# A change to a kernel

A Trainium2 kernel in Tile for eight cores. Each change is traced through the code before it is run; then its result is given, and at the end why.

## The inputs

From the reference program:

~~~python
kernel_name = 'mk_macaron_d1_jaxref_r4_7e7b45'
_drawn_inputs = setup_float32
def setup_float32(seed: int=0):
    np.random.seed(seed)
    _w = jnp.asarray
    def _L0_attn_setup():
        import jax, jax.numpy as jnp
        import numpy as np
        DT = 0.01
        DAMP_MIN = 0.0005
        BATCH, SEQ, D_IN, N_STATE = (16, 512, 256, 128)
        key = jax.random.key(0)
        k1, k2, k3, k4, k5 = jax.random.split(key, 5)
        u = jax.random.normal(k1, (BATCH, SEQ, D_IN), jnp.float32)
        A_real = jnp.minimum(jax.random.normal(k2, (N_STATE,), jnp.float32) * 0.1 - DAMP_MIN, -DAMP_MIN)
        A_imag = jax.random.normal(k3, (N_STATE,), jnp.float32)
        B = jax.random.normal(k4, (N_STATE, D_IN), jnp.float32) * 0.02
        C = jax.random.normal(k5, (D_IN, N_STATE), jnp.float32) * 0.02
        return {'u': u, 'A_real': A_real, 'A_imag': A_imag, 'B': B, 'C': C}
    _L0_attn_in = _L0_attn_setup()
    def _L0_ffn_setup():
        import jax, jax.numpy as jnp
        import numpy as np
        B, S, D, E, F = (2, 512, 256, 8, 1024)
        key = jax.random.key(0)
        ks = jax.random.split(key, 4)
        return {'hidden_states': jax.random.normal(ks[0], (B, S, D), dtype=jnp.float32), 'Wr': jax.random.normal(ks[1], (D, E), dtype=jnp.float32) * (1.0 / np.sqrt(D)), 'W1': jax.random.normal(ks[2], (E, D, F), dtype=jnp.float32) * (1.0 / np.sqrt(D)), 'b1': jnp.zeros((E, F), dtype=jnp.float32), 'W2': jax.random.normal(ks[3], (E, F, D), dtype=jnp.float32) * (1.0 / np.sqrt(F)), 'b2': jnp.zeros((E, D), dtype=jnp.float32)}
    _L0_ffn_in = _L0_ffn_setup()
    _d = {'L0_attn_u': _L0_attn_in['u'], 'L0_attn_A_real': _L0_attn_in['A_real'], 'L0_attn_A_imag': _L0_attn_in['A_imag'], 'L0_attn_B': _L0_attn_in['B'], 'L0_attn_C': _L0_attn_in['C'], 'L0_ffn_Wr': _L0_ffn_in['Wr'], 'L0_ffn_W1': _L0_ffn_in['W1'], 'L0_ffn_b1': _L0_ffn_in['b1'], 'L0_ffn_W2': _L0_ffn_in['W2'], 'L0_ffn_b2': _L0_ffn_in['b2']}
    _x0 = _d['L0_attn_u']
    _d['L0_attn_u'] = jax.random.normal(jax.random.fold_in(jax.random.key(0), 1), (1, 4096, 256), dtype=_x0.dtype)
    del _x0
    return _d
def setup_float32(seed=0):
    import zlib
    import numpy as np
    out = dict(_drawn_inputs(seed))
    spreads = {'L0_ffn_b1': (0.0, 0.279), 'L0_ffn_b2': (0.0, 0.1)}
    factors = {}
    for name, (base, spread) in spreads.items():
        noise = np.random.default_rng([zlib.crc32(name.encode()), seed]).standard_normal(out[name].shape)
        drawn = base * np.exp(spread * noise) if base else spread * noise
        out[name] = jnp.asarray(drawn.astype(out[name].dtype))
    for name, factor in factors.items():
        out[name] = (out[name] * factor).astype(out[name].dtype)
    return out
def setup_inputs():
    return {k: jnp.asarray(v).astype(jnp.bfloat16) for k, v in setup_float32(0).items()}
~~~

## The kernel

This version passes the check below.

~~~python
import math
from concourse import mybir
import concourse.bass as bass
from concourse.libnrt import PhysicalAddress, get_dma_mask_from_physical, logical_to_physical_core_id
F32 = mybir.dt.float32
BF16 = mybir.dt.bfloat16
F16 = mybir.dt.float16
ALU = mybir.AluOpType
ACTF = mybir.ActivationFunctionType
AX = mybir.AxisListType
E = 8
CAP = 64
BIG = 1024.0
def input_shard_spec():
    return {"L0_attn_u": (None, ("core_a", "core_b", "hbm"), None)}
class K:
    def __init__(self, tc, ins, outs, const, work, psum):
        self.tc, self.nc, self.ins, self.outs = tc, tc.nc, ins, outs
        self.c, self.w, self.ps = const, work, psum
    def bank(self, name, shape=None, dtype=F32, tag="h"):
        shape = shape or [128, 512]
        return self.ps.tile(shape, dtype, name=name, tag=tag)
    def loads(self):
        nc, c, ins = self.nc, self.c, self.ins
        self.x = c.tile([128, 4, 256], BF16, name="x")
        nc.sync.dma_start(out=self.x[:], in_=ins["L0_attn_u"][0].rearrange("(p j) d -> p j d", j=4))
        self.wr = c.tile([128, 2, 8], BF16, name="wr")
        nc.scalar.dma_start(out=self.wr[:], in_=ins["L0_ffn_Wr"].rearrange("(k p) e -> p k e", p=128))
        self.bmat = c.tile([128, 256], BF16, name="bmat")
        self.cmat = c.tile([128, 2, 128], BF16, name="cmat")
        self.b1r = c.tile([64, 128], BF16, name="b1r")
        self.ari = c.tile([128, 2], BF16, name="ari")
        nc.scalar.dma_start(out=self.ari[:, 0:1], in_=ins["L0_attn_A_real"].rearrange("(n o) -> n o", o=1))
        nc.scalar.dma_start(out=self.ari[:, 1:2], in_=ins["L0_attn_A_imag"].rearrange("(n o) -> n o", o=1))
        nc.scalar.dma_start(out=self.b1r[:], in_=ins["L0_ffn_b1"].rearrange("e (k p) -> (e k) p", p=128))
        self.w1 = c.tile([128, 8, 2, 1024], BF16, name="w1")
        self.w2 = c.tile([128, 8, 8, 256], BF16, name="w2")
        self.b2 = c.tile([8, 256], BF16, name="b2")
        nc.scalar.dma_start(out=self.b2[:], in_=ins["L0_ffn_b2"][:, :])
        for e in range(E):
            nc.sync.dma_start(out=self.w1[:, e], in_=ins["L0_ffn_W1"][e].rearrange("(k p) f -> p k f", p=128))
            nc.sync.dma_start(out=self.w2[:, e], in_=ins["L0_ffn_W2"][e].rearrange("(k p) d -> p k d", p=128))
            if e == 3:
                nc.scalar.dma_start(out=self.bmat[:], in_=ins["L0_attn_B"][:, :])
                nc.scalar.dma_start(out=self.cmat[:], in_=ins["L0_attn_C"].rearrange("(k p) n -> p k n", p=128))
    def consts(self):
        nc, c = self.nc, self.c
        warm = c.tile([128, 1], F32, name="warm")
        nc.vector.memset(warm[:], 0.0)
        nc.scalar.activation(out=warm[:], in_=warm[:], func=ACTF.Gelu)
        self.ident = c.tile([128, 128], BF16, name="ident")
        nc.gpsimd.memset(self.ident[:], 1.0)
        nc.gpsimd.affine_select(out=self.ident[:], in_=self.ident[:], compare_op=ALU.is_equal, fill=0.0,
                                base=0, pattern=[[-1, 128]], channel_multiplier=1)
        self.ltri = c.tile([128, 128], BF16, name="ltri")
        nc.gpsimd.memset(self.ltri[:], 1.0)
        nc.gpsimd.affine_select(out=self.ltri[:], in_=self.ltri[:], compare_op=ALU.is_gt, fill=0.0,
                                base=0, pattern=[[1, 128]], channel_multiplier=-1)
        self.ones = c.tile([128, 128], BF16, name="ones")
        nc.vector.memset(self.ones[:], 1.0)
        self.ones16 = c.tile([128, 64], F16, name="ones16")
        nc.vector.memset(self.ones16[:], 1.0)
        self.ident16 = c.tile([128, 128], F16, name="ident16")
        nc.vector.tensor_copy(out=self.ident16[:], in_=self.ident[:])
        self.iota = c.tile([128, 512], F16, name="iota")
        nc.gpsimd.iota(self.iota[:], pattern=[[256, 8], [1, 64]], base=0, channel_multiplier=0,
                       allow_small_or_imprecise_dtypes=True)
        self.e256 = c.tile([1, 4, 8], BF16, name="e256")
        nc.gpsimd.iota(self.e256[:], pattern=[[0, 4], [256, 8]], base=0, channel_multiplier=0,
                       allow_small_or_imprecise_dtypes=True)
        self.rev = c.tile([128, 8], F32, name="rev")
        nc.gpsimd.iota(self.rev[:], pattern=[[-1, 8]], base=8, channel_multiplier=0,
                       allow_small_or_imprecise_dtypes=True)
        self.ptsc = c.tile([128, 8], F32, name="ptsc")
        for s in range(2):
            nc.gpsimd.iota(self.ptsc[64 * s:64 * s + 64, :], pattern=[[256, 8]], base=0, channel_multiplier=1,
                           allow_small_or_imprecise_dtypes=True)
        self.mhalf = c.tile([128, 4], F32, name="mhalf")
        nc.gpsimd.memset(self.mhalf[:], -0.5)
        sps = self.bank("sps", [128, 8], tag="m")
        for k in range(2):
            nc.tensor.matmul(sps[:], lhsT=self.ones[:], rhs=self.wr[:, k, :], start=(k == 0), stop=(k == 1))
        ssum = c.tile([128, 8], F32, name="ssum")
        nc.vector.tensor_scalar(out=ssum[:], in0=sps[:], scalar1=-1.0 / 256, scalar2=None, op0=ALU.mult)
        self.wrc = c.tile([128, 2, 10], F32, name="wrc")
        nc.vector.memset(self.wrc[:, :, 8], -1.0 / 256)
        nc.vector.memset(self.wrc[:, :, 9], -1.0 / 4096)
        nc.vector.tensor_tensor(out=self.wrc[:, :, 0:8], in0=self.wr[:], in1=ssum[:].unsqueeze(1).to_broadcast([128, 2, 8]), op=ALU.add)
        self.wrh = c.tile([128, 2, 2, 10], BF16, name="wrh")
        nc.vector.tensor_copy(out=self.wrh[:, 0], in_=self.wrc[:])
        nc.vector.tensor_tensor(out=self.wrh[:, 1], in0=self.wrc[:], in1=self.wrh[:, 0], op=ALU.subtract)
    def consts2(self):
        nc, c = self.nc, self.c
        bps = self.bank("bps", [128, 64], BF16, tag="m")
        nc.tensor.transpose(bps[:], self.b1r[:], self.ident[0:64, 0:64])
        self.b1 = c.tile([128, 8, 8], F32, name="b1")
        nc.vector.tensor_copy(out=self.b1[:].rearrange("p e k -> p (e k)"), in_=bps[:])
    def consts3(self):
        nc, c = self.nc, self.c
        self.bt = c.tile([128, 2, 128], BF16, name="bt")
        self.ct = c.tile([128, 266], BF16, name="ct")
        tp = self.bank("tpb", [128, 2, 2, 128], BF16, tag="m")
        for k in range(2):
            nc.tensor.transpose(tp[:, 0, k], self.bmat[:, k * 128:(k + 1) * 128], self.ident[:])
            nc.tensor.transpose(tp[:, 1, k], self.cmat[:, k, :], self.ident[:])
        nc.scalar.copy(out=self.bt[:], in_=tp[:, 0])
        nc.scalar.copy(out=self.ct[:, 0:256].rearrange("p (k d) -> p k d", k=2), in_=tp[:, 1])
    def consts4(self):
        nc = self.nc
        cw = self.bank("cw", [128, 10], tag="m")
        for i in range(4):
            nc.tensor.matmul(cw[:], lhsT=self.cmat[:, i % 2, :], rhs=self.wrh[:, i // 2, i % 2, :], start=(i == 0), stop=(i == 3))
        nc.scalar.copy(out=self.ct[:, 256:266], in_=cw[:])
    def tables(self):
        nc, c = self.nc, self.c
        g = nc.gpsimd
        TT = lambda o, a, b, op: g.tensor_tensor(out=o, in0=a, in1=b, op=op)
        t = lambda n, *w: c.tile([128, *(w or (1,))], F32, name=n)
        cneg1, chalf = t("cneg1"), t("chalf")
        g.memset(cneg1[:], -1.0)
        g.memset(chalf[:], 0.5)
        z = t("z", 2)
        g.tensor_scalar(out=z[:], in0=self.ari[:], scalar1=0.005, scalar2=0.0, op0=ALU.mult, op1=ALU.add)
        zr, zi = z[:, 0:1], z[:, 1:2]
        mp, sq, den, rden = t("mp", 2), t("sq", 2), t("den"), t("rden")
        g.tensor_scalar(out=mp[:, 0:1], in0=zr, scalar1=-1.0, scalar2=1.0, op0=ALU.mult, op1=ALU.add)
        g.tensor_scalar(out=mp[:, 1:2], in0=zr, scalar1=1.0, scalar2=1.0, op0=ALU.mult, op1=ALU.add)
        omz, opz = mp[:, 0:1], mp[:, 1:2]
        TT(sq[:, 0:1], omz, omz, ALU.mult)
        TT(sq[:, 1:2], zi, zi, ALU.mult)
        TT(den[:], sq[:, 0:1], sq[:, 1:2], ALU.add)
        TT(rden[:], den[:], cneg1[:], ALU.pow)
        a, be, tmp = t("a", 2), t("be", 2), t("tmp", 2)
        TT(tmp[:, 0:1], opz, omz, ALU.mult)
        TT(tmp[:, 0:1], tmp[:, 0:1], sq[:, 1:2], ALU.subtract)
        TT(tmp[:, 1:2], zi, zi, ALU.add)
        TT(a[:], tmp[:], rden[:].to_broadcast([128, 2]), ALU.mult)
        TT(be[:, 0:1], omz, rden[:], ALU.mult)
        TT(be[:, 1:2], zi, rden[:], ALU.mult)
        g.tensor_scalar(out=be[:], in0=be[:], scalar1=0.1, scalar2=0.0, op0=ALU.mult, op1=ALU.add)
        self.nbi = t("nbi")
        g.tensor_scalar(out=self.nbi[:], in0=be[:, 1:2], scalar1=-1.0, scalar2=0.0, op0=ALU.mult, op1=ALU.add)
        self.be = be
        a2, r2, self.r, rr = t("a2", 2), t("r2"), t("r"), t("rr")
        TT(a2[:], a[:], a[:], ALU.mult)
        TT(r2[:], a2[:, 0:1], a2[:, 1:2], ALU.add)
        g.tensor_scalar(out=r2[:], in0=r2[:], scalar1=1e-30, scalar2=0.0, op0=ALU.max, op1=ALU.add)
        TT(self.r[:], r2[:], chalf[:], ALU.pow)
        TT(rr[:], self.r[:], cneg1[:], ALU.pow)
        self.a, self.rr = a, rr
    def cmul(self, eng, out, x, p, L, s=""):
        t = lambda n, *w: self.c.tile([128, *w], F32, name=n + s, tag=n + s)
        s1, s2, pm = t("s1", 2, 256), t("s2", 2, 256), t("pm", 2, 1)
        eng.tensor_scalar(out=pm[:, 0], in0=p[:, 1], scalar1=-1.0, scalar2=0.0, op0=ALU.mult, op1=ALU.add)
        eng.tensor_copy(out=pm[:, 1], in_=p[:, 1])
        eng.tensor_tensor(out=s1[:, :, 0:L], in0=x, in1=p[:, 0:1].to_broadcast([128, 2, L]), op=ALU.mult)
        eng.tensor_tensor(out=s2[:, :, 0:L], in0=x[:, ::-1], in1=pm[:].to_broadcast([128, 2, L]), op=ALU.mult)
        eng.tensor_tensor(out=out, in0=s1[:, :, 0:L], in1=s2[:, :, 0:L], op=ALU.add)
    def tables_b(self):
        nc, c = self.nc, self.c
        g = nc.gpsimd
        TT = lambda o, a, b, op: g.tensor_tensor(out=o, in0=a, in1=b, op=op)
        t = lambda n, *w: c.tile([128, *(w or (1,))], F32, name=n)
        self.u, self.rt = t("u", 2, 513), t("rt", 513)
        u, rt = self.u, self.rt
        g.memset(u[:, 0, 0:1], 1.0)
        g.memset(u[:, 1, 0:1], 0.0)
        g.memset(rt[:, 0:1], 1.0)
        TT(u[:, :, 1], self.a[:], self.rr[:].to_broadcast([128, 2]), ALU.mult)
        g.tensor_copy(out=rt[:, 1:2], in_=self.r[:])
        L = 1
        while L < 512:
            lo, hi = slice(1, L + 1), slice(L + 1, 2 * L + 1)
            self.cmul(g, u[:, :, hi], u[:, :, lo], u[:, :, L:L + 1], L)
            TT(rt[:, hi], rt[:, lo], rt[:, L:L + 1].to_broadcast([128, L]), ALU.mult)
            L *= 2
        self.at = c.tile([128, 2, 513], BF16, name="at")
        TT(self.at[:], u[:], rt[:].unsqueeze(1).to_broadcast([128, 2, 513]), ALU.mult)
    def tables_d(self):
        nc, c = self.nc, self.c
        g = nc.gpsimd
        TT = lambda o, a, b, op: g.tensor_tensor(out=o, in0=a, in1=b, op=op)
        t = lambda n, *w: c.tile([128, *(w or (1,))], F32, name=n)
        u, rt, be = self.u, self.rt, self.be
        cmul = lambda *a: self.cmul(g, *a)
        cr, A0, A1, A2, A4 = t("cr", 2, 16), t("A0", 2, 1), t("A1", 2, 1), t("A2", 2, 1), t("A4", 2, 1)
        g.memset(cr[:], 0.0)
        g.tensor_copy(out=cr[:, :, 7], in_=be[:])
        TT(A0[:, :, 0], u[:, :, 256], rt[:, 256:257].to_broadcast([128, 2]), ALU.mult)
        cmul(A1[:], A0[:], A0[:], 1)
        cmul(cr[:, :, 6:7], cr[:, :, 7:8], A1[:], 1)
        cmul(A2[:], A1[:], A1[:], 1)
        cmul(cr[:, :, 4:6], cr[:, :, 6:8], A2[:], 2)
        cmul(A4[:], A2[:], A2[:], 1)
        cmul(cr[:, :, 0:4], cr[:, :, 4:8], A4[:], 4)
        sel, seln = t("sel", 2, 8), t("seln", 8)
        g.tensor_copy(out=sel[:], in_=cr[:, :, bass.ds(8 - self.pid, 8)])
        g.tensor_scalar(out=seln[:], in0=sel[:, 1], scalar1=-1.0, scalar2=0.0, op0=ALU.mult, op1=ALU.add)
        self.wa, self.wb = t("wa", 8, 2), t("wb", 8, 2)
        g.tensor_copy(out=self.wa[:, :, 0], in_=sel[:, 0])
        g.tensor_copy(out=self.wa[:, :, 1], in_=seln[:])
        g.tensor_copy(out=self.wb[:, :, 0], in_=seln[:])
        g.tensor_scalar(out=self.wb[:, :, 1], in0=sel[:, 0], scalar1=-1.0, scalar2=0.0, op0=ALU.mult, op1=ALU.add)
    def tables_late(self):
        nc, c = self.nc, self.c
        self.ub = c.tile([128, 2, 512], F32, name="ub")
        self.ubt = c.tile([128, 2, 512], F32, name="ubt")
        ui = self.u[:, 1, 0:512]
        nc.scalar.activation(out=self.ubt[:, 0], in_=ui, func=ACTF.Copy, scale=self.nbi[:])
        nc.scalar.activation(out=self.ubt[:, 1], in_=ui, func=ACTF.Copy, scale=self.be[:, 0:1])
    def tables_ub(self):
        for i in range(2):
            self.nc.vector.scalar_tensor_tensor(out=self.ub[:, i], in0=self.u[:, 0, 0:512], scalar=self.be[:, i:i + 1], in1=self.ubt[:, i],
                                                op0=ALU.mult, op1=ALU.add)
    def tables_rev(self):
        self.atv = self.c.tile([128, 2, 4, 128], BF16, name="atv")
        for i in range(2):
            self.nc.scalar.copy(out=self.atv[:, i], in_=self.at[:, i, 0:512][:, ::-1].rearrange("n (p j) -> n j p", j=4))
    def tables_kt(self):
        nc = self.nc
        self.kt = self.c.tile([128, 2, 4, 128], BF16, name="kt")
        tp = self.bank("tpk", [128, 2, 4, 128], BF16, tag="m")
        for i in range(2):
            for j in range(4):
                nc.tensor.transpose(tp[:, i, j], self.atv[:, i, j], self.ident[:])
        nc.scalar.copy(out=self.kt[:], in_=tp[:])
    def rstd_of(self, var, s, n):
        g = self.nc.gpsimd
        rstd = self.w.tile([128, n], F32, name=f"rstd{s}")
        ve = self.w.tile([128, n], F32, name=f"ve{s}")
        g.tensor_scalar(out=ve[:], in0=var, scalar1=1e-5, scalar2=0.0, op0=ALU.add, op1=ALU.add)
        g.tensor_tensor(out=rstd[:], in0=ve[:], in1=self.mhalf[:, 0:n], op=ALU.pow)
        return rstd
    def xj(self, j):
        return self.acc[j // 2][:, j % 2]
    def add_x(self):
        nc = self.nc
        self.acc = [self.bank(f"acc{h}", [128, 2, 256], tag=f"acc{h}") for h in range(2)]
        for j in range(4):
            nc.tensor.matmul(self.xj(j), lhsT=self.ident[:], rhs=self.x[:, j], start=(j % 2 == 0), stop=False, skip_group_check=True)
    def first_logits(self):
        nc = self.nc
        lps = self.bank("lps1", [128, 4, 10], tag="m")
        xt = self.transpose_tokens(self.x, "r1")
        for j in range(4):
            for i in range(4):
                nc.tensor.matmul(lps[:, j], lhsT=xt[:, i % 2, j], rhs=self.wrh[:, i // 2, i % 2, :], start=(i == 0), stop=(i == 3))
        return lps
    def transpose_tokens(self, x, s):
        nc = self.nc
        xt = self.w.tile([128, 2, 4, 128], BF16, name=f"xt{s}")
        for k in range(2):
            tp = self.bank(f"tx{s}{k}", [128, 4, 128], BF16)
            for j in range(4):
                nc.tensor.transpose(tp[:, j], x[:, j, k * 128:(k + 1) * 128], self.ident[:])
            if k:
                nc.scalar.copy(out=xt[:, k], in_=tp[:])
            else:
                nc.vector.tensor_copy(out=xt[:, k], in_=tp[:])
        return xt
    def ffn(self, lps, s, hook, mid):
        nc, w = self.nc, self.w
        V = nc.vector
        b3 = lambda ap: ap.unsqueeze(2).to_broadcast([128, 4, 8])
        be_ = lambda ap: ap.unsqueeze(1).to_broadcast([128, 4, 8])
        t8 = lambda n, dt=F32: w.tile([128, 4, 8], dt, name=f"{n}{s}")
        t4 = lambda n: w.tile([128, 4], F32, name=f"{n}{s}")
        lg = lps[:, :, 0:8]
        src = self.xj if s == 2 else (lambda j: self.x[:, j])
        nm = w.tile([128, 4, 2], F32, name=f"nm{s}")
        V.tensor_copy(out=nm[:], in_=lps[:, :, 8:10])
        mx = t4("mx")
        V.tensor_reduce(out=mx[:], in_=lg, axis=AX.X, op=ALU.max)
        d, oh = t8("d"), t8("oh", BF16)
        V.tensor_tensor(out=d[:], in0=lg, in1=b3(mx[:]), op=ALU.subtract)
        key, km = t8("key"), t4("km")
        V.scalar_tensor_tensor(out=key[:], in0=d[:], scalar=0.0, in1=be_(self.rev[:]), op0=ALU.is_ge, op1=ALU.mult)
        V.tensor_reduce(out=km[:], in_=key[:], axis=AX.X, op=ALU.max)
        V.tensor_tensor(out=oh[:], in0=key[:], in1=b3(km[:]), op=ALU.is_equal)
        var = w.tile([128, 4, 2], F32, name=f"var{s}")
        junk = w.tile([128, 256], BF16, name=f"junk{s}")
        for j in (2, 3):
            nc.scalar.activation(out=junk[:], in_=src(j), func=ACTF.Square, bias=nm[:, j, 1:2], scale=1.0 / 16, accum_out=var[:, j, 1:2])
        rstd = [None, self.rstd_of(var[:, 2:4, 1], f"f{s}1", 2)]
        st = w.tile([128, 2, 6], F32, name=f"stf{s}")
        for j in range(2):
            V.bn_stats(out=st[:, j], in_=src(j))
            V.bn_aggr(out=var[:, j], in_=st[:, j])
        rstd[0] = self.rstd_of(var[:, 0:2, 1], f"f{s}0", 2)
        mid()
        xc = w.tile([128, 4, 256], BF16, name=f"xc{s}")
        for j in (2, 3, 0, 1):
            nc.scalar.activation(out=xc[:, j], in_=src(j), func=ACTF.Identity, bias=nm[:, j, 0:1])
        pps = self.bank(f"pps{s}", [128, 4, 8], tag="y")
        ohv = oh[:].rearrange("p (s j) e -> p s j e", j=2)
        pv = pps[:].rearrange("p (s j) e -> p s j e", j=2)
        nc.tensor.matmul(pps[:], lhsT=self.ones[0:1, :], rhs=self.e256[:], start=True, stop=False, skip_group_check=True)
        nc.tensor.matmul(pps[:], lhsT=self.ltri[:], rhs=oh[:], start=False, stop=False, skip_group_check=True)
        nc.tensor.matmul(pv[:, :, 1, :], lhsT=self.ones[:], rhs=ohv[:, :, 0, :], start=False, stop=True, skip_group_check=True)
        pe, col = t8("pe"), t4("col")
        V.tensor_tensor(out=pe[:], in0=pps[:], in1=oh[:], op=ALU.mult)
        V.tensor_reduce(out=col[:], in_=pe[:], axis=AX.X, op=ALU.add)
        P = w.tile([128, 4, 512], F16, name=f"P{s}", tag="P")
        xg = w.tile([128, 2, 8, 2, 64], BF16, name=f"xg{s}", tag="xg")
        gps = {}
        for h in (1, 0):
            for j in (2 * h, 2 * h + 1):
                V.tensor_scalar(out=P[:, j], in0=self.iota[:], scalar1=col[:, j:j + 1], scalar2=rstd[h][:, j % 2:j % 2 + 1], op0=ALU.is_equal, op1=ALU.mult)
            for k in range(2):
                gps[h, k] = self.bank(f"gps{s}{h}{k}")
                for j in range(2):
                    nc.tensor.matmul(gps[h, k][:], lhsT=xc[:, 2 * h + j, k * 128:(k + 1) * 128], rhs=P[:, 2 * h + j, :],
                                     start=(j == 0), stop=(j == 1))
        th, num, dn, p05 = t8("th"), t8("num"), t8("dn"), t4("p05")
        for h in range(2):
            V.tensor_tensor(out=th[:, 2 * h:2 * h + 2], in0=d[:, 2 * h:2 * h + 2], in1=rstd[h][:].unsqueeze(2).to_broadcast([128, 2, 8]), op=ALU.mult)
        for h in (1, 0):
            V.tensor_copy(out=xg[:, 0, :, h, :], in_=gps[h, 0][:].rearrange("p (e r) -> p e r", r=64))
            nc.scalar.copy(out=xg[:, 1, :, h, :], in_=gps[h, 1][:].rearrange("p (e r) -> p e r", r=64))
        PT = w.tile([128, 8, 256], BF16, name=f"PT{s}", tag="PT")
        oht = w.tile([8, 4, 128], BF16, name=f"oht{s}")
        ctb = w.tile([128, 2, 256], F16, name=f"ctb{s}")
        nc.scalar.activation(out=th[:], in_=th[:], func=ACTF.Tanh, scale=0.5)
        ctp = self.bank(f"ctp{s}", [128, 2, 2, 128], tag="m")
        dgs = [[w.tile([128, 128], F16, name=f"dg{s}{i}{j}") for j in range(4)] for i in range(2)]
        ohp = t8("ohp", BF16)
        def weights1():
            V.tensor_scalar(out=num[:], in0=th[:], scalar1=1.0, scalar2=None, op0=ALU.add)
            V.tensor_scalar(out=dn[:], in0=th[:], scalar1=-1.0, scalar2=1.0, op0=ALU.mult, op1=ALU.add)
            V.reciprocal(out=dn[:], in_=dn[:])
            V.tensor_tensor(out=num[:], in0=num[:], in1=dn[:], op=ALU.mult)
            V.tensor_reduce(out=p05[:], in_=num[:], axis=AX.X, op=ALU.add)
            V.tensor_scalar(out=p05[:], in0=p05[:], scalar1=2.0, scalar2=None, op0=ALU.mult)
            V.reciprocal(out=p05[:], in_=p05[:])
            V.tensor_tensor(out=ohp[:], in0=oh[:], in1=b3(p05[:]), op=ALU.mult)
        def weights2():
            for i, v in enumerate((col, p05)):
                for j in range(4):
                    V.tensor_scalar(out=dgs[i][j][:], in0=self.ident16[:], scalar1=v[:, j:j + 1], scalar2=None, op0=ALU.mult)
        def weights3():
            for i in range(2):
                for j in range(4):
                    h = j // 2
                    nc.tensor.matmul(ctp[64 * h:64 * h + 64, i, j % 2], lhsT=self.ones16[:], rhs=dgs[i][j][:], start=True, stop=True)
            nc.scalar.copy(out=ctb[:].rearrange("p i t -> p (i t)"), in_=ctp[:].rearrange("p i j t -> p (i j t)"))
        def weights4():
            otp = self.bank(f"otp{s}", [8, 4, 128], BF16, tag="m")
            for j in range(4):
                nc.tensor.transpose(otp[:, j], ohp[:, j], self.ident[:])
            nc.scalar.copy(out=oht[:], in_=otp[:])
        ysb = w.tile([128, 8, 256], BF16, name=f"ysb{s}", tag="ysb")
        hts = {}
        def slots(e):
            V.scalar_tensor_tensor(out=PT[:, e], in0=ctb[:, 0], scalar=self.ptsc[:, e:e + 1], in1=ctb[:, 1], op0=ALU.is_equal, op1=ALU.mult)
        def up(e):
            hb = w.tile([128, 8, 128], BF16, name=f"hb{s}{e}", tag="hb")
            ht = w.tile([128, 8, 128], BF16, name=f"ht{s}{e}", tag="ht")
            hts[e] = ht
            for q in range(2):
                hp = self.bank(f"hp{s}{e}{q}", [128, 4, 128])
                for f in range(4):
                    for k in range(2):
                        ff = 4 * q + f
                        nc.tensor.matmul(hp[:, f], lhsT=self.w1[:, e, k, ff * 128:(ff + 1) * 128],
                                         rhs=xg[:, k, e].rearrange("p s r -> p (s r)"), start=(k == 0), stop=(k == 1))
                V.tensor_tensor(out=hb[:, 4 * q:4 * q + 4], in0=hp[:],
                                in1=self.b1[:, e, 4 * q:4 * q + 4].unsqueeze(2).to_broadcast([128, 4, 128]), op=ALU.add)
                nc.scalar.activation(out=ht[:, 4 * q:4 * q + 4], in_=hb[:, 4 * q:4 * q + 4], func=ACTF.Gelu)
        def down(e):
            ht = hts.pop(e)
            yp = self.bank(f"yp{s}{e}", [128, 256], tag="y")
            for f in range(8):
                nc.tensor.matmul(yp[:], lhsT=ht[:, f], rhs=self.w2[:, e, f], start=(f == 0), stop=(f == 7))
            nc.scalar.copy(out=ysb[:, e], in_=yp[:])
        def back(e, hs):
            for j in range(2):
                for h in hs:
                    nc.tensor.matmul(self.acc[h][:, j], lhsT=PT[64 * h:64 * h + 64, e, j * 128:(j + 1) * 128],
                                     rhs=ysb[64 * h:64 * h + 64, e], start=False, stop=(e == 7), skip_group_check=True)
        todo = {0: weights1, 1: weights2, 2: weights3, 3: weights4}
        for e in range(E):
            up(e)
            if e >= 1:
                down(e - 1)
            if e in todo:
                todo[e]()
            if e == 5:
                for j in range(4):
                    nc.tensor.matmul(self.xj(j), lhsT=oht[:, j], rhs=self.b2[:], start=False, stop=False, skip_group_check=True)
            if e >= 4:
                slots(2 * e - 8)
                slots(2 * e - 7)
            hook(e)
        for e in range(6):
            back(e, (0, 1))
        down(7)
        for h in range(2):
            back(6, (h,))
            back(7, (h,))
    def ssm(self):
        nc, w, tc = self.nc, self.w, self.tc
        V = nc.vector
        xn = w.tile([128, 4, 256], BF16, name="xns")
        st = w.tile([128, 4, 6], F32, name="sts")
        mv = [w.tile([128, 2, 2], F32, name=f"mv{h}") for h in range(2)]
        nmr = [w.tile([128, 2], F32, name=f"nmrs{h}") for h in range(2)]
        rstd = [None, None]
        def stats(j):
            V.bn_stats(out=st[:, j], in_=self.xj(j))
            V.bn_aggr(out=mv[j // 2][:, j % 2], in_=st[:, j])
        def shift(h):
            V.scalar_tensor_tensor(out=nmr[h][:], in0=mv[h][:, :, 0], scalar=-1.0, in1=rstd[h][:], op0=ALU.mult, op1=ALU.mult)
        x1 = w.tile([128, 4, 256], F32, name="x1")
        xhl = w.tile([128, 2, 4, 256], BF16, name="xhl")
        def copies(h):
            nc.scalar.copy(out=x1[:, 2 * h:2 * h + 2], in_=self.acc[h][:])
            nc.scalar.copy(out=xhl[:, 0, 2 * h:2 * h + 2], in_=self.acc[h][:])
        stats(0)
        stats(1)
        copies(1)
        rstd[0] = self.rstd_of(mv[0][:, :, 1], "s0", 2)
        stats(2)
        stats(3)
        copies(0)
        rstd[1] = self.rstd_of(mv[1][:, :, 1], "s1", 2)
        shift(0)
        for j in range(2):
            nc.scalar.activation(out=xn[:, j], in_=self.xj(j), func=ACTF.Identity, bias=nmr[0][:, j:j + 1], scale=rstd[0][:, j:j + 1])
        shift(1)
        for j in range(2):
            V.tensor_scalar(out=xn[:, 2 + j], in0=self.xj(2 + j), scalar1=rstd[1][:, j:j + 1], scalar2=nmr[1][:, j:j + 1], op0=ALU.mult, op1=ALU.add)
        self.tables_ub()
        for h in range(2):
            nc.gpsimd.tensor_tensor(out=xhl[:, 1, 2 * h:2 * h + 2], in0=x1[:, 2 * h:2 * h + 2], in1=xhl[:, 0, 2 * h:2 * h + 2], op=ALU.subtract)
        gp = self.bank("gp", [128, 2, 256], tag="y")
        tx = [self.bank(f"txs{k}", [128, 4, 128], BF16) for k in range(2)]
        for j in range(4):
            for i in range(2):
                nc.tensor.matmul(gp[:, i], lhsT=self.kt[:, i, j], rhs=xn[:, j], start=(j == 0 and i == 0), stop=(j == 3), skip_group_check=True)
            if j < 2:
                for k in range(2):
                    nc.tensor.transpose(tx[k][:, j], xn[:, j, k * 128:(k + 1) * 128], self.ident[:])
        for k in range(2):
            for j in range(2, 4):
                nc.tensor.transpose(tx[k][:, j], xn[:, j, k * 128:(k + 1) * 128], self.ident[:])
        es = w.tile([128, 2], F32, name="es")
        ej = w.tile([128, 256], F32, name="ej")
        for i in range(2):
            V.scalar_tensor_tensor(out=ej[:], in0=gp[:, i], scalar=1.0, in1=self.bmat[:], op0=ALU.mult, op1=ALU.mult,
                                   accum_out=es[:, i:i + 1])
        xt = w.tile([128, 2, 4, 128], BF16, name="xts")
        nc.scalar.copy(out=xt[:, 0], in_=tx[0][:])
        V.tensor_copy(out=xt[:, 1], in_=tx[1][:])
        wps = [self.bank(f"wp{i}", [128, 4, 128]) for i in range(2)]
        for i, k in ((0, 0), (0, 1), (1, 0), (1, 1)):
            wp = wps[1 - i]
            nc.tensor.matmul(wp[:].rearrange("n j p -> n (j p)"), lhsT=self.bt[:, k], rhs=xt[:, k].rearrange("d j p -> d (j p)"),
                             start=(k == 0), stop=(k == 1))
        every = w.tile([128, 8, 2], F32, name="every")
        with tc.collective(replica_groups=[list(range(8))], shared_outs=[every[:]], sems=1) as cc:
            (recv,) = cc.sems
            cc.remote_dma_broadcast_einops(every[:], es[:], remote_sem=recv, repeat="R p f -> S p R f")
            cc.wait_inc(recv, 16, acquire=[every[:]])
        tv = lambda ap: ap.rearrange("n (p j) -> n p j", j=4)
        hc = w.tile([128, 2, 512], BF16, name="hc")
        v = [w.tile([128, 512], F32, name=f"v{i}") for i in range(2)]
        g = [w.tile([128, 512], F32, name=f"g{i}") for i in range(2)]
        wsb = w.tile([128, 4, 128], F32, name="wsb")
        nc.scalar.copy(out=wsb[:], in_=wps[1][:])
        nc.gpsimd.tensor_tensor(out=tv(v[1][:]), in0=wsb[:].rearrange("n j p -> n p j"), in1=tv(self.u[:, 1, 0:512]), op=ALU.mult)
        V.tensor_tensor(out=tv(v[0][:]), in0=wps[0][:].rearrange("n j p -> n p j"), in1=tv(self.u[:, 0, 0:512]), op=ALU.mult)
        for i in range(2):
            V.tensor_tensor_scan(out=g[i][:], data0=self.r[:].to_broadcast([128, 512]), data1=v[i][:], initial=0.0,
                                 op0=ALU.mult, op1=ALU.add)
            V.tensor_tensor(out=hc[:, i], in0=g[i][:], in1=self.ub[:, i], op=ALU.mult)
        xhlt = w.tile([128, 2, 2, 4, 128], BF16, name="xhlt")
        for i in range(2):
            tp = self.bank(f"tx1{i}", [128, 2, 4, 128], BF16)
            for k in range(2):
                for j in range(4):
                    nc.tensor.transpose(tp[:, k, j], xhl[:, i, j, k * 128:(k + 1) * 128], self.ident[:])
            nc.scalar.copy(out=xhlt[:, i], in_=tp[:])
        lps = self.bank("lps2", [128, 4, 10], tag="m")
        for j in range(4):
            for n, (i, q, k) in enumerate((i, q, k) for i, q in ((0, 0), (0, 1), (1, 0)) for k in range(2)):
                nc.tensor.matmul(lps[:, j], lhsT=xhlt[:, i, k, j], rhs=self.wrh[:, q, k], start=(j == 0 and n == 0), stop=False, skip_group_check=True)
        for i in range(2):
            for o, cs in ((lambda j: lps[:, j], slice(256, 266)), (self.xj, slice(0, 256))):
                for j in range(4):
                    nc.tensor.matmul(o(j), lhsT=hc[:, i, j:512:4], rhs=self.ct[:, cs], start=False, stop=False, skip_group_check=True)
        hin = w.tile([128, 2], F32, name="hin")
        hj = w.tile([128, 16], F32, name="hj")
        for i, wt in enumerate((self.wa, self.wb)):
            V.scalar_tensor_tensor(out=hj[:], in0=every[:].rearrange("n c i -> n (c i)"), scalar=1.0,
                                   in1=wt[:].rearrange("n c i -> n (c i)"), op0=ALU.mult, op1=ALU.mult, accum_out=hin[:, i:i + 1])
        cts = w.tile([128, 2, 266], BF16, name="cts")
        V.tensor_scalar(out=cts[:, 0], in0=self.ct[:], scalar1=hin[:, 0:1], scalar2=None, op0=ALU.mult)
        nc.scalar.mul(out=cts[:, 1], in_=self.ct[:], mul=hin[:, 1:2])
        for j in range(4):
            for i in range(2):
                nc.tensor.matmul(lps[:, j], lhsT=self.at[:, i, 1 + j:513:4], rhs=cts[:, i, 256:266], start=False, stop=(i == 1), skip_group_check=True)
        for j in range(4):
            for i in range(2):
                nc.tensor.matmul(self.xj(j), lhsT=self.at[:, i, 1 + j:513:4], rhs=cts[:, i, 0:256], start=False, stop=False, skip_group_check=True)
        return lps
    def finish(self):
        nc, tc = self.nc, self.tc
        res = [self.c.tile([128, 2, 256], BF16, name=f"res{h}") for h in range(2)]
        every = [self.c.tile([128, 8, 512], BF16, name=f"allout{h}") for h in range(2)]
        out = self.outs[0][0].rearrange("(r p h j) d -> h p r (j d)", r=8, p=128, h=2)
        for h in range(2):
            if h:
                nc.vector.tensor_copy(out=res[h][:], in_=self.acc[h][:])
            else:
                nc.scalar.copy(out=res[h][:], in_=self.acc[h][:])
        with tc.collective(replica_groups=[list(range(8))], shared_outs=[e[:] for e in every], sems=2) as cc:
            for arm in tc.SwitchCoreId([mybir.EngineType.Pool], n=128):
                rank = arm.logical % 8
                root = logical_to_physical_core_id(arm.logical - rank, 0, trn_type="TRN2")
                pa = PhysicalAddress.from_phys(root)
                if rank:
                    for h in range(2):
                        cc.remote_dma(every[h][:, rank], res[h][:].rearrange("p j d -> p (j d)"), remote_sem=cc.sems[h],
                                      pid=pa.pnc, routing_id=pa.rid,
                                      dma_engine_mask=get_dma_mask_from_physical(arm.pa.phys, root))
                else:
                    cc.wait_entry_barrier(synchronizes=[e[:] for e in every])
                    incs = sum(bin(get_dma_mask_from_physical(logical_to_physical_core_id(arm.logical + r, 0, trn_type="TRN2"), root)).count("1")
                               for r in range(1, 8))
                    for h in range(2):
                        cc.wait_inc(cc.sems[h], incs, acquire=[every[h][:]])
        with tc.If(self.spid == 0):
            for h in range(2):
                nc.sync.dma_start(out=out[h, :, 0], in_=res[h][:].rearrange("p j d -> p (j d)"))
            for h in range(2):
                nc.sync.dma_start(out=out[h, :, 1:8], in_=every[h][:, 1:8])
def kernel(tc, ins, outs):
    with tc.sbuf_pool(name="const", bufs=1) as const, tc.sbuf_pool(name="work", bufs=1) as work, \
            tc.psum_pool(name="psum", bufs=1) as psum:
        orig = work.tile
        def wtile(shape, dtype, name=None, tag=None):
            return orig(shape, dtype, name=name, tag=tag or name, bufs={"hb": 2, "ht": 3}.get(tag, 1))
        class W: tile = staticmethod(wtile)
        porig = psum.tile
        def ptile(shape, dtype, name=None, tag=None):
            return porig(shape, dtype, name=name, tag=tag, bufs={"h": 4}.get(tag, 1))
        class PS: tile = staticmethod(ptile)
        k = K(tc, ins, outs, const, W, PS)
        k.spid = tc.nc.sync.partition_id()
        k.pid = tc.nc.gpsimd.partition_id()
        k.loads()
        k.consts()
        k.consts2()
        lps = k.first_logits()
        k.add_x()
        ET = mybir.EngineType
        def hook(e):
            if e == 4:
                k.consts3()
            if e == 5:
                k.consts4()
            if e == 6:
                k.tables_rev()
                k.tables_late()
            if e == 7:
                k.tables_kt()
        def mid():
            k.tables_b()
            k.tables_d()
        with tc.manual_schedule(engines={ET.PE, ET.DVE, ET.Activation, ET.Pool}):
            k.tables()
            k.ffn(lps, 1, hook, mid)
            lps = k.ssm()
            k.ffn(lps, 2, lambda e: None, lambda: None)
        k.finish()
~~~

## The check

Each version is built for the chip and then run in the instruction-level simulator with its race detector on. The run must end, and the outputs must be finite and agree with the reference within bounds. A version can fail by a data race, a semaphore race, a deadlock, NaN or inf, wrong values, a read of memory that it has not written, or a refusal by the build. The simulator fills memory that was never written with NaN and refuses most reads of bytes that still belong to an earlier tile. Tile gives a tile its slot at its first write; tiles of one tag take their slots in the order in which the code first writes them, while other ready work may be reordered; a deadlock over slots is found when the kernel is built. The race detector takes semaphore waits and drains, with what follows from them, as order. Queue order serves between TensorE's matmuls and transposes, except in the row-tile case below; on another engine it does not order a compute instruction's write after an earlier compute instruction's read, whatever the distance. It also counts as data races, when nothing orders them, two engines on one PSUM bank and 32-partition quadrant, reads included; two matmuls from different row tiles of one tiling mode into one bank and quadrant; and two Pool instructions in which different Q7 cores both read or both write the same 16 partitions, the cores being counted from each operand's start partition. A wait on an engine's compute instruction covers its earlier compute instructions. Most reads of SBUF or PSUM bytes last written under another tensor's name are refused, padding included.

## Change 1, to the kernel above

~~~diff
--- before.py
+++ after.py
@@ -40,7 +40,7 @@
         for e in range(E):
             nc.sync.dma_start(out=self.w1[:, e], in_=ins["L0_ffn_W1"][e].rearrange("(k p) f -> p k f", p=128))
             nc.sync.dma_start(out=self.w2[:, e], in_=ins["L0_ffn_W2"][e].rearrange("(k p) d -> p k d", p=128))
-            if e == 3:
+            if e == 1:
                 nc.scalar.dma_start(out=self.bmat[:], in_=ins["L0_attn_B"][:, :])
                 nc.scalar.dma_start(out=self.cmat[:], in_=ins["L0_attn_C"].rearrange("(k p) n -> p k n", p=128))
     def consts(self):
@@ -58,6 +58,8 @@
                                 base=0, pattern=[[1, 128]], channel_multiplier=-1)
         self.ones = c.tile([128, 128], BF16, name="ones")
         nc.vector.memset(self.ones[:], 1.0)
+        self.idle = c.tile([128, 512], BF16, name="idle")
+        nc.vector.memset(self.idle[:], 0.0)
         self.ones16 = c.tile([128, 64], F16, name="ones16")
         nc.vector.memset(self.ones16[:], 1.0)
         self.ident16 = c.tile([128, 128], F16, name="ident16")
@@ -89,9 +91,13 @@
         self.wrh = c.tile([128, 2, 2, 10], BF16, name="wrh")
         nc.vector.tensor_copy(out=self.wrh[:, 0], in_=self.wrc[:])
         nc.vector.tensor_tensor(out=self.wrh[:, 1], in0=self.wrc[:], in1=self.wrh[:, 0], op=ALU.subtract)
+    def warm(self, n):
+        for _ in range(n):
+            t = self.bank("idle_out")
+            self.nc.tensor.matmul(t[:], lhsT=self.ones[:], rhs=self.idle[:], start=True, stop=True)
     def consts2(self):
         nc, c = self.nc, self.c
-        bps = self.bank("bps", [128, 64], BF16, tag="m")
+        bps = self.bank("bps", [128, 64], BF16)
         nc.tensor.transpose(bps[:], self.b1r[:], self.ident[0:64, 0:64])
         self.b1 = c.tile([128, 8, 8], F32, name="b1")
         nc.vector.tensor_copy(out=self.b1[:].rearrange("p e k -> p (e k)"), in_=bps[:])
@@ -130,6 +136,14 @@
         TT(sq[:, 1:2], zi, zi, ALU.mult)
         TT(den[:], sq[:, 0:1], sq[:, 1:2], ALU.add)
         TT(rden[:], den[:], cneg1[:], ALU.pow)
+        self.tab = (z, mp, sq, rden, cneg1, chalf)
+    def tables_a(self):
+        nc, c = self.nc, self.c
+        g = nc.gpsimd
+        TT = lambda o, a, b, op: g.tensor_tensor(out=o, in0=a, in1=b, op=op)
+        t = lambda n, *w: c.tile([128, *(w or (1,))], F32, name=n)
+        z, mp, sq, rden, cneg1, chalf = self.tab
+        zi, omz, opz = z[:, 1:2], mp[:, 0:1], mp[:, 1:2]
         a, be, tmp = t("a", 2), t("be", 2), t("tmp", 2)
         TT(tmp[:, 0:1], opz, omz, ALU.mult)
         TT(tmp[:, 0:1], tmp[:, 0:1], sq[:, 1:2], ALU.subtract)
@@ -295,8 +309,10 @@
         ohv = oh[:].rearrange("p (s j) e -> p s j e", j=2)
         pv = pps[:].rearrange("p (s j) e -> p s j e", j=2)
         nc.tensor.matmul(pps[:], lhsT=self.ones[0:1, :], rhs=self.e256[:], start=True, stop=False, skip_group_check=True)
+        self.warm(2 if s == 1 else 0)
         nc.tensor.matmul(pps[:], lhsT=self.ltri[:], rhs=oh[:], start=False, stop=False, skip_group_check=True)
         nc.tensor.matmul(pv[:, :, 1, :], lhsT=self.ones[:], rhs=ohv[:, :, 0, :], start=False, stop=True, skip_group_check=True)
+        self.warm(3)
         pe, col = t8("pe"), t4("col")
         V.tensor_tensor(out=pe[:], in0=pps[:], in1=oh[:], op=ALU.mult)
         V.tensor_reduce(out=col[:], in_=pe[:], axis=AX.X, op=ALU.add)
@@ -377,19 +393,18 @@
                 for h in hs:
                     nc.tensor.matmul(self.acc[h][:, j], lhsT=PT[64 * h:64 * h + 64, e, j * 128:(j + 1) * 128],
                                      rhs=ysb[64 * h:64 * h + 64, e], start=False, stop=(e == 7), skip_group_check=True)
-        todo = {0: weights1, 1: weights2, 2: weights3, 3: weights4}
+        todo = {2: weights1, 3: weights2, 4: weights3, 5: weights4}
         for e in range(E):
             up(e)
             if e >= 1:
                 down(e - 1)
             if e in todo:
                 todo[e]()
-            if e == 5:
+            if e == 6:
                 for j in range(4):
                     nc.tensor.matmul(self.xj(j), lhsT=oht[:, j], rhs=self.b2[:], start=False, stop=False, skip_group_check=True)
-            if e >= 4:
-                slots(2 * e - 8)
-                slots(2 * e - 7)
+            for q in {5: (0, 1), 6: (2, 3, 4), 7: (5, 6, 7)}.get(e, ()):
+                slots(q)
             hook(e)
         for e in range(6):
             back(e, (0, 1))
@@ -412,45 +427,43 @@
             V.scalar_tensor_tensor(out=nmr[h][:], in0=mv[h][:, :, 0], scalar=-1.0, in1=rstd[h][:], op0=ALU.mult, op1=ALU.mult)
         x1 = w.tile([128, 4, 256], F32, name="x1")
         xhl = w.tile([128, 2, 4, 256], BF16, name="xhl")
-        def copies(h):
-            nc.scalar.copy(out=x1[:, 2 * h:2 * h + 2], in_=self.acc[h][:])
-            nc.scalar.copy(out=xhl[:, 0, 2 * h:2 * h + 2], in_=self.acc[h][:])
-        stats(0)
-        stats(1)
-        copies(1)
-        rstd[0] = self.rstd_of(mv[0][:, :, 1], "s0", 2)
-        stats(2)
-        stats(3)
-        copies(0)
-        rstd[1] = self.rstd_of(mv[1][:, :, 1], "s1", 2)
+        for h in range(2):
+            stats(2 * h)
+            stats(2 * h + 1)
+            rstd[h] = self.rstd_of(mv[h][:, :, 1], f"s{h}", 2)
+        nc.scalar.copy(out=x1[:, 2:4], in_=self.acc[1][:])
+        nc.scalar.copy(out=x1[:, 0:2], in_=self.acc[0][:])
         shift(0)
         for j in range(2):
             nc.scalar.activation(out=xn[:, j], in_=self.xj(j), func=ACTF.Identity, bias=nmr[0][:, j:j + 1], scale=rstd[0][:, j:j + 1])
         shift(1)
         for j in range(2):
             V.tensor_scalar(out=xn[:, 2 + j], in0=self.xj(2 + j), scalar1=rstd[1][:, j:j + 1], scalar2=nmr[1][:, j:j + 1], op0=ALU.mult, op1=ALU.add)
-        self.tables_ub()
+        nc.scalar.copy(out=xhl[:, 0], in_=x1[:])
         for h in range(2):
             nc.gpsimd.tensor_tensor(out=xhl[:, 1, 2 * h:2 * h + 2], in0=x1[:, 2 * h:2 * h + 2], in1=xhl[:, 0, 2 * h:2 * h + 2], op=ALU.subtract)
+        self.warm(8)
         gp = self.bank("gp", [128, 2, 256], tag="y")
         tx = [self.bank(f"txs{k}", [128, 4, 128], BF16) for k in range(2)]
-        for j in range(4):
-            for i in range(2):
-                nc.tensor.matmul(gp[:, i], lhsT=self.kt[:, i, j], rhs=xn[:, j], start=(j == 0 and i == 0), stop=(j == 3), skip_group_check=True)
-            if j < 2:
-                for k in range(2):
-                    nc.tensor.transpose(tx[k][:, j], xn[:, j, k * 128:(k + 1) * 128], self.ident[:])
-        for k in range(2):
-            for j in range(2, 4):
-                nc.tensor.transpose(tx[k][:, j], xn[:, j, k * 128:(k + 1) * 128], self.ident[:])
+        G = lambda j: [nc.tensor.matmul(gp[:, i], lhsT=self.kt[:, i, j], rhs=xn[:, j], start=(j == 0 and i == 0), stop=(j == 3), skip_group_check=True)
+                       for i in range(2)]
+        T = lambda j: [nc.tensor.transpose(tx[k][:, j], xn[:, j, k * 128:(k + 1) * 128], self.ident[:]) for k in range(2)]
+        G(0)
+        T(0)
+        G(1)
+        T(1)
+        T(2)
+        G(2)
+        T(3)
+        G(3)
         es = w.tile([128, 2], F32, name="es")
         ej = w.tile([128, 256], F32, name="ej")
-        for i in range(2):
-            V.scalar_tensor_tensor(out=ej[:], in0=gp[:, i], scalar=1.0, in1=self.bmat[:], op0=ALU.mult, op1=ALU.mult,
-                                   accum_out=es[:, i:i + 1])
         xt = w.tile([128, 2, 4, 128], BF16, name="xts")
         nc.scalar.copy(out=xt[:, 0], in_=tx[0][:])
         V.tensor_copy(out=xt[:, 1], in_=tx[1][:])
+        for i in range(2):
+            V.scalar_tensor_tensor(out=ej[:], in0=gp[:, i], scalar=1.0, in1=self.bmat[:], op0=ALU.mult, op1=ALU.mult,
+                                   accum_out=es[:, i:i + 1])
         wps = [self.bank(f"wp{i}", [128, 4, 128]) for i in range(2)]
         for i, k in ((0, 0), (0, 1), (1, 0), (1, 1)):
             wp = wps[1 - i]
@@ -473,6 +486,7 @@
             V.tensor_tensor_scan(out=g[i][:], data0=self.r[:].to_broadcast([128, 512]), data1=v[i][:], initial=0.0,
                                  op0=ALU.mult, op1=ALU.add)
             V.tensor_tensor(out=hc[:, i], in0=g[i][:], in1=self.ub[:, i], op=ALU.mult)
+        self.warm(4)
         xhlt = w.tile([128, 2, 2, 4, 128], BF16, name="xhlt")
         for i in range(2):
             tp = self.bank(f"tx1{i}", [128, 2, 4, 128], BF16)
@@ -484,7 +498,10 @@
         for j in range(4):
             for n, (i, q, k) in enumerate((i, q, k) for i, q in ((0, 0), (0, 1), (1, 0)) for k in range(2)):
                 nc.tensor.matmul(lps[:, j], lhsT=xhlt[:, i, k, j], rhs=self.wrh[:, q, k], start=(j == 0 and n == 0), stop=False, skip_group_check=True)
-        for i in range(2):
+        self.warm(2)
+        for i in range(2):
+            if i:
+                self.warm(5)
             for o, cs in ((lambda j: lps[:, j], slice(256, 266)), (self.xj, slice(0, 256))):
                 for j in range(4):
                     nc.tensor.matmul(o(j), lhsT=hc[:, i, j:512:4], rhs=self.ct[:, cs], start=False, stop=False, skip_group_check=True)
@@ -499,41 +516,40 @@
         for j in range(4):
             for i in range(2):
                 nc.tensor.matmul(lps[:, j], lhsT=self.at[:, i, 1 + j:513:4], rhs=cts[:, i, 256:266], start=False, stop=(i == 1), skip_group_check=True)
-        for j in range(4):
+        for j in (2, 3, 0, 1):
             for i in range(2):
                 nc.tensor.matmul(self.xj(j), lhsT=self.at[:, i, 1 + j:513:4], rhs=cts[:, i, 0:256], start=False, stop=False, skip_group_check=True)
         return lps
     def finish(self):
         nc, tc = self.nc, self.tc
-        res = [self.c.tile([128, 2, 256], BF16, name=f"res{h}") for h in range(2)]
-        every = [self.c.tile([128, 8, 512], BF16, name=f"allout{h}") for h in range(2)]
-        out = self.outs[0][0].rearrange("(r p h j) d -> h p r (j d)", r=8, p=128, h=2)
-        for h in range(2):
-            if h:
-                nc.vector.tensor_copy(out=res[h][:], in_=self.acc[h][:])
+        res = [self.c.tile([128, 256], BF16, name=f"res{j}") for j in range(4)]
+        every = [self.c.tile([128, 8, 256], BF16, name=f"allout{j}") for j in range(4)]
+        out = self.outs[0][0].rearrange("(r p j) d -> j p r d", r=8, p=128)
+        for j in range(4):
+            if j < 2:
+                nc.scalar.copy(out=res[j][:], in_=self.xj(j))
             else:
-                nc.scalar.copy(out=res[h][:], in_=self.acc[h][:])
-        with tc.collective(replica_groups=[list(range(8))], shared_outs=[e[:] for e in every], sems=2) as cc:
+                nc.vector.tensor_copy(out=res[j][:], in_=self.xj(j))
+        with tc.collective(replica_groups=[list(range(8))], shared_outs=[e[:] for e in every], sems=4) as cc:
             for arm in tc.SwitchCoreId([mybir.EngineType.Pool], n=128):
                 rank = arm.logical % 8
                 root = logical_to_physical_core_id(arm.logical - rank, 0, trn_type="TRN2")
                 pa = PhysicalAddress.from_phys(root)
                 if rank:
-                    for h in range(2):
-                        cc.remote_dma(every[h][:, rank], res[h][:].rearrange("p j d -> p (j d)"), remote_sem=cc.sems[h],
-                                      pid=pa.pnc, routing_id=pa.rid,
+                    for j in range(4):
+                        cc.remote_dma(every[j][:, rank], res[j][:], remote_sem=cc.sems[j], pid=pa.pnc, routing_id=pa.rid,
                                       dma_engine_mask=get_dma_mask_from_physical(arm.pa.phys, root))
                 else:
                     cc.wait_entry_barrier(synchronizes=[e[:] for e in every])
                     incs = sum(bin(get_dma_mask_from_physical(logical_to_physical_core_id(arm.logical + r, 0, trn_type="TRN2"), root)).count("1")
                                for r in range(1, 8))
-                    for h in range(2):
-                        cc.wait_inc(cc.sems[h], incs, acquire=[every[h][:]])
+                    for j in range(4):
+                        cc.wait_inc(cc.sems[j], incs, acquire=[every[j][:]])
         with tc.If(self.spid == 0):
-            for h in range(2):
-                nc.sync.dma_start(out=out[h, :, 0], in_=res[h][:].rearrange("p j d -> p (j d)"))
-            for h in range(2):
-                nc.sync.dma_start(out=out[h, :, 1:8], in_=every[h][:, 1:8])
+            for j in range(4):
+                nc.sync.dma_start(out=out[j, :, 0], in_=res[j][:])
+            for j in range(4):
+                nc.sync.dma_start(out=out[j, :, 1:8], in_=every[j][:, 1:8])
 def kernel(tc, ins, outs):
     with tc.sbuf_pool(name="const", bufs=1) as const, tc.sbuf_pool(name="work", bufs=1) as work, \
             tc.psum_pool(name="psum", bufs=1) as psum:
@@ -550,24 +566,27 @@
         k.pid = tc.nc.gpsimd.partition_id()
         k.loads()
         k.consts()
-        k.consts2()
-        lps = k.first_logits()
-        k.add_x()
         ET = mybir.EngineType
         def hook(e):
-            if e == 4:
+            if e == 2:
                 k.consts3()
-            if e == 5:
+            if e == 3:
                 k.consts4()
             if e == 6:
                 k.tables_rev()
                 k.tables_late()
             if e == 7:
                 k.tables_kt()
+                k.tables_ub()
         def mid():
+            k.consts2()
+            k.tables_a()
             k.tables_b()
             k.tables_d()
         with tc.manual_schedule(engines={ET.PE, ET.DVE, ET.Activation, ET.Pool}):
+            k.warm(4)
+            lps = k.first_logits()
+            k.add_x()
             k.tables()
             k.ffn(lps, 1, hook, mid)
             lps = k.ssm()
~~~

### Trace

1. Hunks in order.
 - `loads`: the bmat/cmat DMAs move from e == 3 to e == 1 on the scalar queue.
 - `consts`: adds `idle`, [128, 512] BF16, zeroed on DVE.
 - New method `warm(n)`: n matmuls into `idle_out`, tag "h".
 - `consts2`: bps moves from tag "m" to tag "h".
 - `tables` is split; its second half becomes `tables_a`.
 - `ffn`: adds warm(2 or 0) and warm(3) around the pps matmuls; `todo` moves two trips later; b2 moves to e == 6; slots are regrouped.
 - `ssm`: stats come before the x1 copies, xhl[:, 0] comes from x1, `tables_ub` leaves, G/T order changes, es comes after xt, and warm(8), warm(4), warm(2), warm(5) are added.
 - `finish`: four res/allout pieces and four semaphores.
 - `kernel`: consts2 and tables_a go into `mid`; first_logits and add_x go inside the manual schedule; consts3/consts4 go to hooks 2/3; tables_ub goes to hook 7.

2. New names. `tables_a` unpacks `z, mp, sq, rden, cneg1, chalf` and rebuilds `zi, omz, opz`. The moved body uses exactly those plus `TT`, `t`, `g`; `den` is needed only for rden, which stays behind. `self.a`, `self.rr`, `self.r`, `self.be`, `self.nbi` are set before `tables_b`, since `mid` calls a, b, d in that order. The local tile `warm` in `consts` does not shadow the method `self.warm`. No name is missing.

3. Legality of the warm matmul. lhsT is ones [128, 128] BF16, rhs is idle [128, 512] BF16, and the output is [128, 512] F32, which is 2048 bytes, one bank. Both operands are memset in `consts` before the first call. The Trainium skill's PSUM page limits one matmul's output to one bank, and 512 fp32 columns fill it exactly. Legal.

4. PSUM space. Tags are h (4), m, y, acc0, acc1: 8 banks, as before. `idle_out` and bps reuse "h".
 Does a warm matmul with start=True clear bits of an open group? Its zero region is its own bank. The open groups at the calls are pps (tag y), acc0/acc1 and lps2 (tag m); none shares an h bank. So pps, opened before warm(2), still accumulates afterwards.

5. Slots of "h", in first-write order: idle ×4, txr10, txr11, bps, idle ×2, idle ×3, then gps 10, 11, 00, 01.
 Could a warm matmul wait for a reader that waits for a later PE instruction? txr10/txr11 are read by DVE/ScalarE copies traced in first_logits. bps is read by the b1 copy traced in consts2. Each needs only earlier PE work.
 In `ssm`: idle ×8, txs0, txs1, wp1, wp0, idle ×4, tx10, tx11, idle ×2, idle ×5. The third and fourth tiles of warm(4) may take the banks of wp1 and wp0. Their readers are `nc.scalar.copy(out=wsb[:]...` and the v[0] multiply, both traced before warm(4). The DVE queue ahead of v[0] has the xt copy, needing all T(j), and the es reductions, needing all G(j); these PE instructions precede wps.
 In ffn 2, warm(3) follows tx10/tx11, whose Act copies are traced earlier. Every reader precedes the next claimant in program order, so no cycle arises, whichever slot is chosen.

6. `idle_out` is never read, so stale bytes cannot be read under its name. The next writer of its bank is again TensorE, and queue order serves between TensorE instructions. All warm matmuls use the full 128 rows, so no row tile differs among them. A reader of the next tile waits on a later PE instruction, which covers the warm one.

7. Tag "m" (one slot), order: sps, lps1, tpb (hook 2), cw (hook 3), ctp (e = 4), otp (e = 5), tpk (hook 7), lps2, ctp2, otp2.
 ctp is created by `bank` early, yet takes its slot at its first write in weights3. At e = 2, lps1's readers (nm, mx, d) are long traced. tpb's readers are two Act copies before cw; cw's reader is one Act copy before ctp; ctb's copy comes before otp; oht's copy before tpk.
 Had bps stayed in "m", it would have followed lps1, also read earlier; in "h" the question does not occur. Closed.

8. `mid` and b1. b1 is written by DVE in mid of ffn 1; its first read is in `up(0)`, later on the same DVE queue, with Tile supplying the wait. ffn 2 has an empty mid and reuses b1. The transpose reads ident[0:64, 0:64] and b1r, both written earlier.

9. Expert loop by hand.
 - e = 0: up(0). e = 1: up(1), down(0).
 - e = 2: weights1, then consts3 in ffn 1. bmat/cmat were issued in `loads`.
 - e = 3: weights2 reads p05 of weights1; consts4 writes ct[:, 256:266] after consts3 created ct.
 - e = 4: weights3 writes ctb.
 - e = 5: weights4 writes oht from ohp; slots 0, 1 read ctb.
 - e = 6: b2 matmuls read oht; slots 2, 3, 4; tables_rev and tables_late write atv and ubt.
 - e = 7: slots 5, 6, 7; tables_kt; tables_ub.
 All eight PT slices precede back(0..7). ht is popped one trip late as before, so three buffers suffice.

10. `tables_ub` at hook 7: `ub` and `ubt` are allocated at hook 6, ubt is written there by ScalarE, and u and be by Pool in mid. The Pool chain (tables, rstd, tables_a, b, d) depends on no later DVE or ScalarE work. hc reads ub later in `ssm`. No missing writer and no cycle.

11. `ssm` start. Do DVE stats and ScalarE copies collide in one bank? stats(0..3) are all traced before the x1 copies, and Tile serializes two engines on the same bank of one tensor. The xn work follows: ScalarE on acc[0], DVE on acc[1] after the x1[2:4] copy. x1 covers 2:4 and 0:2, all four pieces, before xhl[:, 0] copies it whole. The BF16 rounding of x1 equals that of acc, so the Pool residual is unchanged.

12. gp: G(0) has start only for i = 0, clearing the bank; i = 1 finds clear bits and overwrites. G(1), G(2), G(3) add, with stop at j = 3. T(0..3) writes every tx[k][:, j] before the xt copies. es follows all of gp. The reordered j loop (2, 3, 0, 1) only permutes sums.

13. lps2 opens with j == 0, n == 0; warm(2) and warm(5) write other banks, so its bits survive. The final `stop=(i == 1)` is unchanged.

14. `finish`. j = 0, 1 read acc[0] on ScalarE; j = 2, 3 read acc[1] on DVE: separate banks. Token = 512r + 4p + j, so "(r p j) d -> j p r d" matches the load "(p j) d" with j = 4 and 8·128·4 = 4096. `every[j][:, rank]` is [128, 256], as is res[j]. Size: 4·8·256·2 = 16384 bytes, equal to the old 2·8·512·2; idle adds 1024 bytes.

15. Semaphores. Each cc.sems[j] gets one remote DMA from each of ranks 1..7, and the wait uses the sum of those seven masks' bits. That is the full sum, so no partial count can meet it. Root slot 0 is unwritten, but only 1:8 is read, and out[j, :, 0] comes from res[j]. How the builder allots four semaphores is not printed; four is small against 256.

16. Weighing. The riskiest new access is warm(4) reclaiming the banks of wp1 and wp0; it closes with the wsb copy and v[0] multiply being traced ahead of it. No fault was met in data flow, slot order, bank use or counts. The forecast is a pass, with residual doubt in builder details of the moved manual-schedule section.

Verdict before the run: it passes the check (chance of passing: 88 in 100).

### Result

The version passed the check.

## Why change 1 passed

A near version deadlocked:

~~~text
concourse.bass_interp.DeadlockException: Deadlock detected!
Tile bps_226 (needed by I-227, InstMatmult from kernel.py::101) is waiting for a slot of tag 'm' of pool 'psum' (bufs=1); all of that tag's slots are held by lps1_190.
If the tiles on a line above must be live at the same time, raise bufs= for their tag or give some of them another tag.
Core 0, ins I-229, InstTensorCopy from kernel.py::103 deadlocked waiting for instruction I-227, InstMatmult from kernel.py::101 to complete in instruction I-229
Core 0, ins I-247, InstTensorCopy from kernel.py::285 deadlocked waiting for instruction I-229, InstTensorCopy from kernel.py::103 to start in instruction I-247
[cut]
~~~

From that version to this one:

~~~diff
--- before.py
+++ after.py
@@ -98,5 +98,5 @@
     def consts2(self):
         nc, c = self.nc, self.c
-        bps = self.bank("bps", [128, 64], BF16, tag="m")
+        bps = self.bank("bps", [128, 64], BF16)
         nc.tensor.transpose(bps[:], self.b1r[:], self.ident[0:64, 0:64])
         self.b1 = c.tile([128, 8, 8], F32, name="b1")
@@ -580,4 +580,5 @@
                 k.tables_ub()
         def mid():
+            k.consts2()
             k.tables_a()
             k.tables_b()
@@ -587,5 +588,4 @@
             lps = k.first_logits()
             k.add_x()
-            k.consts2()
             k.tables()
             k.ffn(lps, 1, hook, mid)
~~~

The easiest place to break was `bps`, the PSUM tile that brings in `b1`. In the near version `consts2` stood after `add_x()` and before `tables()`, inside the manual schedule, and `bps` used tag `m`, which has one slot.

The message says `bps_226`, needed by I-227, waits for that slot and `lps1_190` holds it. I-229, from `kernel.py::103`, waits for I-227; by the hunk, which puts `def consts2` at line 98, line 101 is the transpose into `bps` and line 103 the `b1` copy. I-247, an InstTensorCopy from `kernel.py::285`, is the `nm` copy, `in_=lps[:, :, 8:10]`, counting back from the hunk that starts at line 309 of the new file; it waits for I-229 to start. `lps1` is freed only after its readers `nm`, `mx` and `d`, all on DVE behind the `b1` copy. That closes the cycle; the printout is cut.

The message shows both halves: the next tile of a one-slot tag waits until the holder gives the slot up, and the `nm` copy cannot start before the `b1` copy that the manual schedule put ahead of it on DVE.

This version breaks the cycle twice. `bps = self.bank("bps", [128, 64], BF16)` takes tag `h`, whose four slots pass on from tiles with earlier readers or, for `idle_out`, with none. `k.consts2()` in `mid` puts the `b1` copy after all three `lps1` readers. Either edit alone would cut the printed cycle; not run. In the kernel before, `k.consts2()` stood before `first_logits`, outside the manual schedule, so `bps` took `m` ahead of `lps1`.

On a chip. No chip run of this version is shown, and a pass in the simulator leaves that open.

The trace in hindsight. The forecast was right. Steps 5, 7 and 8 carry the case: `bps` in `h` follows txr10 and txr11, the three readers of `lps1` are traced before `mid()`, and `b1` is written before `up(0)` reads it. Step 7 even says `bps` left in `m` would follow an `lps1` already read; that holds for the `mid` position only and is not run. The trace did not see that the place of the `b1` copy on the DVE queue was the danger, and step 16 ranked the warm(4) banks first. Recounted: 4·8·256·2 = 16384 bytes, and `idle` is 1024 bytes per partition. The pass settles step 15's doubt about four semaphores and step 16's about the moved manual section, for the simulator only.

To carry over. When a PSUM tile's transpose and copy move into a manually scheduled section, check that the readers of the tile holding its one-slot tag stand before that copy on the same engine, or that the tile uses another tag.
